# A change to a kernel

A Trainium2 kernel in raw Bass. Each change is traced through the code before it is run; then its result is given, and at the end why.

## The kernel

This version passes the check below. Parts that the changes do not touch are left out, as marked.

~~~python
from contextlib import ExitStack, nullcontext
from math import ceil
import concourse.bass as bass
from concourse import mybir
ALU = mybir.AluOpType
ACT = mybir.ActivationFunctionType
AX_X = mybir.AxisListType.X
F32 = mybir.dt.float32
BF16 = mybir.dt.bfloat16
I32 = mybir.dt.int32
I16 = mybir.dt.int16
F16 = mybir.dt.float16
P = 128
BANK = 512
GROUP = BANK // P
UNROLL = 4
AHEAD = 2
RING = 4
BATCH = 2
WIDE = P + 1
# ... lines 21 to 26 left out
FIRST = 1024
# ... lines 28 to 30 left out
        self.N, self.E, self.D, self.T = nodes, edges, dim, types
        self.tiles = ceil(ceil(edges / P) / (GROUP * UNROLL)) * GROUP * UNROLL
# ... lines 33 to 39 left out
        self.sections = self.ntiles
# ... lines 41 to 48 left out
        self.h, self.base = handle, 0
# ... lines 50 to 52 left out
    def __init__(self, e, i, groups, turn=None, rates=None, spare=None, unroll=UNROLL, turns=1):
        self.e, self.i, self.groups, self.turn, self.unroll, self.turns = e, i, groups, turn, unroll, turns
# ... lines 55 to 72 left out
    def wait_ge(self, *pairs, apart=False):
        values = []
        for s, f in pairs:
            if f(self.i) <= 0:
                assert f(self.last()) <= 0
                continue
            rate = f(self.i + self.unroll) - f(self.i)
            if self.turn is None or rate == 0:
                values.append((s, s.at(f(self.i))))
                continue
            r = self.spare[self.used % len(self.spare)]
            self.used += 1
            self.e.reg_add(r, self.rates[rate], s.at(f(self.i)) - rate)
            values.append((s, r))
        if apart and self.turn is not None:
            s, f = pairs[-1]
            self.e.wait_ge(s.h, s.at(f(self.i)))
        for s, value in values:
            self.e.wait_ge(s.h, value)
# ... lines 92 to 132 left out
def gnn_two_layers(nc, x, src, dst, edge_type, edge_weight, w1, b1, w2, b2, edge_emb, q_w, k_w, out):
# ... lines 134 to 136 left out
    with top:
        def sem(name):
            return Sem(top.enter_context(nc.semaphore(name)))
        def tensor(ctx, name, shape, dt=F32):
            return ctx.enter_context(nc.sbuf_tensor(name, shape, dt))
        def dram(name, shape, dt=F32):
            return nc.dram_tensor(name, shape, dt, kind="Internal").ap()
        banks_used = top.enter_context(nc.psum_tensor("banks", [P, 8, BANK], F32))
        bank = [banks_used[:, i, :] for i in range(8)]
# ... lines 146 to 151 left out
        H = P // 2
# ... lines 153 to 155 left out
        ones = tensor(top, "ones", [P, P])
        column = tensor(top, "column", [P, P])
        row = tensor(top, "row", [P, 1])
# ... lines 159 to 163 left out
        with nc.Block() as block:
            @block.gpsimd
            def _(e):
                e.memset(ones[:, :], 1.0)
                e.iota(column[:, :], [[1, P]], base=0, channel_multiplier=0,
                       allow_small_or_imprecise_dtypes=True).then_inc(s_iota.h, 1)
                e.iota(row[:, :], [[1, 1]], base=0, channel_multiplier=1,
                       allow_small_or_imprecise_dtypes=True).then_inc(s_iota.h, 1)
            @block.vector
            def _(e):
                e.wait_ge(s_iota.h, 2)
                e.tensor_scalar(ident[:, :], column[:, :], row[:, 0:1], None, ALU.is_equal).then_inc(s_consts.h, 1)
                e.tensor_scalar(below[:, :], column[:, :], row[:, 0:1], None, ALU.is_lt)
                e.tensor_scalar(above[:, :], column[:, :], row[:, 0:1], None, ALU.is_gt)
                e.tensor_scalar(row_half[:, :], row[:, :], float(z.T), float(-z.T), ALU.is_ge, ALU.mult).then_inc(s_consts.h, 1)
                e.tensor_scalar(step_to_next[:, :], column[0:H, 0:H], -1.0, row[0:H, 0:1], ALU.add, ALU.is_equal).then_inc(s_consts.h, 1)
                e.wait_ge(s_consts.h, 3)
                e.tensor_tensor(row_half[:, :], row_half[:, :], row[:, :], ALU.add)
# ... lines 182 to 195 stand in the diff
            for b in range(blocks):
                mm = e.transpose(bank[b // GROUP][:, b % GROUP * P:b % GROUP * P + P], columns[:, b * P:b * P + P], ident[:, :])
# ... lines 198 to 200 left out
        def vector_turned(e, to, blocks, s):
            for b in of_engine("vector", blocks):
                n = min(GROUP, blocks - b)
                e.tensor_copy(to[:, b:b + n, :], block_of_bank(b, n)).then_inc(s.h, 1)
        def scalar_turned(e, to, blocks, s):
            for b in of_engine("scalar", blocks):
                n = min(GROUP, blocks - b)
                e.activation(to[:, b:b + n, :], block_of_bank(b, n), ACT.Copy).then_inc(s.h, 1)
# ... lines 209 to 212 left out
        class Keys:
            def __init__(self, ctx, name, key_of, only=always, key_at=None):
# ... lines 215 to 223 left out
                low, high, key = self.low, self.high, self.key
                s_blank, s_loaded, s_split = (sem(f"{name}_s_{n}") for n in ("blank", "loaded", "split"))
                s_across, s_turned, s_kept = (sem(f"{name}_s_{n}") for n in ("across", "turned", "kept"))
                copies = turned_count(z.tblocks)
                with ExitStack() as tmp:
                    raw = tensor(tmp, f"{name}_raw", [P, z.tiles], I32)
                    upper = tensor(tmp, f"{name}_upper", [P, z.tiles], I32)
                    turned = tensor(tmp, f"{name}_turned", [P, z.tblocks, P])
                    with nc.Block() as block:
                        @block.gpsimd
                        def _(e):
                            with self.only(e, "gpsimd"):
                                e.memset(raw[:, :], z.N).then_inc(s_blank.h, 1)
                        @block.sync
                        def _(e):
                            with self.only(e, "sync"):
                                e.wait_ge(s_blank.h, 1)
                                load_edges(e, raw, key_of, s_loaded)
# ... lines 242 to 246 left out
                        def _(e):
                            with self.only(e, "vector"):
# ... lines 249 to 255 stand in the diff
                                e.wait_ge(s_split.h, 4)
                                e.tensor_scalar(raw[:, :], raw[:, :], P - 1, None, ALU.bitwise_and).then_inc(s_split.h, 1)
                                e.tensor_copy(high[:, 0:z.tiles], upper[:, :]).then_inc(s_split.h, 1)
                                e.wait_ge(s_split.h, 6)
                                e.tensor_copy(low[:, 0:z.tiles], raw[:, :]).then_inc(s_split.h, 1)
# ... lines 261 to 287 left out
            def vector_hist(self, s):
                if s.live(0):
                    cols = bass.ds(s.at(lambda i: GROUP * i), GROUP)
                    s.wait_ge((self.s_hist, done(2)))
                    self.hot_low_to(s.e, self.hot_low[:, s.slot(0, 2), :, :], cols)
                    self.hot_high_to(s.e, s.slot(0, 2), cols).then_inc(self.s_hot.h, 1)
# ... lines 294 to 314 left out
        def sort_edges(keys, other_of, third_of, third_dt, to, raw=None):
            name, low, high, key, hot_high, only = keys.name, keys.low, keys.high, keys.key, keys.hot_high, keys.only
# ... lines 317 to 321 left out
            s_empty, s_carried, s_filled = (sem(f"{name}_s_{n}") for n in ("empty", "carried", "filled"))
            with ExitStack() as ctx:
# ... lines 324 to 368 left out
                waste = tensor(ctx, f"{name}_waste", [P, 2, GROUP, P])
                rank = tensor(ctx, f"{name}_rank", [P, 2, GROUP])
                base = tensor(ctx, f"{name}_base", [P, 2, GROUP])
# ... lines 372 to 382 left out
                def vector_place(s):
# ... lines 384 to 401 left out
                    if s.live(0):
                        g2, g4 = s.slot(0, 2), s.slot(0, UNROLL)
                        cols = bass.ds(s.at(lambda i: GROUP * i), GROUP)
# ... lines 405 to 409 left out
                def scalar_table(s):
                    e = s.e
                    if s.live(1):
                        g2 = s.slot(1, 2)
                        for t in range(GROUP):
                            s.wait_ge((s_step, lambda i, t=t: GROUP * (i - 1) + t), (s_look, done(3)))
                            e.activation(table[:, g2, t, :], bank[0][0:H, 0:P], ACT.Copy).then_inc(s_table.h, 1)
                    if s.live(0):
                        g4 = s.slot(0, UNROLL)
                        s.wait_ge((sp_scatter[g4], ring_count(UNROLL, UNROLL, 16 * GROUP)))
                        e.activation(load[:, g4, :, :].rearrange("p t w -> p (t w)"),
                                     words[:, :, :].rearrange("p k w -> p (k w)")[:, bass.ds(s.at(lambda i: 4 * GROUP * i), 4 * GROUP)],
                                     ACT.Copy).then_inc(s_load.h, 1)
# ... lines 423 to 433 left out
                def pool_scatter(s):
                    if s.live(3):
                        g4 = s.slot(3, UNROLL)
                        s.wait_ge((s_math, done(3, 4)), (s_load, done(3)), apart=True)
                        for t in range(GROUP):
                            s.e.indirect_dma_start(out=to, out_offset=bass.IndirectOffsetOnAxis(ap=place_to[:, g4, t:t + 1], axis=0),
                                                   in_=load[:, g4, t, :], in_offset=None).then_inc(sp_scatter[g4].h, 16)
                with nc.Block() as block:
                    @block.sync
                    def _(e):
                        with only(e, "sync"):
                            e.wait_ge(s_empty.h, 5)
                            load_edges(e, raw_other, other_of, s_carried)
                            load_edges(e, raw_third, third_of, s_carried)
                            pipeline(e, f"{name}_ps", sync_rows, z.groups, UNROLL, (UNROLL,))
                    @block.vector
                    def _(e):
# ... lines 451 to 457 stand in the diff
                    @block.scalar
                    def _(e):
                        with only(e, "scalar"):
                            e.activation(words[:, 0:z.tiles, 1], key[:, 0:z.tiles], ACT.Copy).then_inc(s_empty.h, 1)
# ... lines 462 to 469 left out
                    def _(e):
                        with only(e, "gpsimd"):
                            e.memset(raw_other[:, :], 0).then_inc(s_empty.h, 1)
                            pipeline(e, f"{name}_pp", pool_scatter, z.groups, UNROLL, (UNROLL, GROUP * UNROLL))
                            for s in sp_scatter:
                                e.wait_ge(s.h, 16 * z.tiles // UNROLL)
        def wide(a):
            return a.unsqueeze(2).to_broadcast([P, z.sections, z.D])
        def vector_norm(e, v, tmp, col, eps, s_norm, s_root):
            e.tensor_reduce(col[:, :], v[:, :, :], AX_X, ALU.add).then_inc(s_norm.h, 1)
# ... lines 480 to 486 left out
            e.tensor_reduce(col[:, :], tmp, AX_X, ALU.add).then_inc(s_norm.h, 1)
# ... lines 488 to 502 left out
        s_copy_idx, s_taken, s_acc, s_rt = sem("s_copy_idx"), sem("s_taken"), sem("s_acc"), sem("s_rt")
# ... lines 504 to 507 left out
        def pool_rows(e, name, rows, idx, of, s_free):
            def batch(b):
                for t in range(BATCH * GROUP):
                    g = b * BATCH + t // GROUP
                    e.indirect_dma_start(out=rows[:, g, t % GROUP, :], out_offset=None, in_=of,
                                         in_offset=bass.IndirectOffsetOnAxis(ap=idx[:, b, t:t + 1], axis=0)).then_inc(sp_tail[g].h, 16)
            for b in range(2):
                e.wait_ge(s_copy_idx.h, s_copy_idx.at(b + 1))
                batch(b)
            freed, copied = e.alloc_register(f"freed_{name}"), e.alloc_register(f"copied_{name}")
            e.reg_mov(freed, s_free.at(BATCH))
            e.reg_mov(copied, s_copy_idx.at(3))
            with e.Fori(0, z.slot_groups // BATCH // 2 - 1):
                for b in range(2):
                    e.wait_ge(s_free.h, s_free.at(BATCH))
                    e.wait_ge(s_free.h, freed)
                    e.wait_ge(s_copy_idx.h, copied)
                    batch(b)
                    e.reg_add(freed, freed, BATCH)
# ... lines 527 to 536 stand in the diff
                    .then_inc(s_copy_idx.h, 1)
        def load_sections(s, e_type, at_section, most, lag):
            _, values = nc.values_load_multi_w_load_instructions(
                at_section[0:1, bass.ds(s.at(lambda i: GROUP * (i - lag)), GROUP)], engines=[e_type],
                min_val=0, max_val=most, skip_runtime_bounds_check_because="a count of sections")
            return values
        S = z.sections
# ... lines 544 to 548 left out
        with ExitStack() as ctx:
# ... lines 550 to 552 left out
            picker = tensor(ctx, "picker", [P, 2 * P], BF16)
            before = tensor(ctx, "before", [P, P], BF16)
            above_half = tensor(ctx, "above_half", [P, P], BF16)
# ... lines 556 to 562 stand in the diff
                lower = tensor(tmp, "sort_lower", [P, all_cols], I32)
                type_at = tensor(tmp, "sort_type_at", [P, all_cols])
                zeros = tensor(tmp, "sort_zeros", [P, z.slot_rows], I32)
                weigh = tensor(tmp, "sort_weigh", [2, 1])
# ... lines 567 to 589 stand in the diff
                        e.tensor_scalar(before[:, :], column[:, :], row[:, 0:1], float(P), ALU.add, ALU.is_ge)
                        e.tensor_copy(above_half[:, :], above[:, :])
                        e.memset(ones_short[:, :], 1.0)
# ... lines 593 to 599 stand in the diff
                        e.tensor_scalar(pay[:, 0, :], dst_raw[:, :], float(FIRST), None, ALU.add)
                        e.wait_ge(s_parts.h, 5)
                        e.tensor_copy(sec_of[:, :], upper[:, :])
                        e.tensor_copy(head_low[:, :], lower[:, :])
                        e.tensor_tensor(pay[:, 1, :], type_at[:, :], lower[:, :], ALU.add)
            others = tensor(ctx, "l0_others", [P, z.slot_tiles + BATCH * GROUP], I32)
# ... lines 606 to 608 left out
            unsorted = tensor(ctx, "unsorted", [1, 1], I32)
            w1_sb, w2_sb = tensor(ctx, "w1_sb", [P, P]), tensor(ctx, "w2_sb", [P, P])
            b1_sb, b2_sb = tensor(ctx, "b1_sb", [P, 1]), tensor(ctx, "b2_sb", [P, P])
# ... lines 612 to 618 stand in the diff
            sp_rows, s_cast, s_across, s_put = sem("l0_sp_rows"), sem("l0_s_cast"), sem("l0_s_across"), sem("l0_s_put")
            with ExitStack() as tmp:
                start = tensor(tmp, "start", [H, 2])
# ... lines 622 to 626 left out
                tile_no = tensor(tmp, "l0_tile_no", [H, z.slot_tiles])
                reached = tensor(tmp, "l0_reached", [H, z.slot_tiles])
# ... lines 629 to 642 stand in the diff
                    border = tensor(counting, "border", [P, H + 1])
                    pad_width, pad_left = divmod(beyond_edges, P)
                    pad_key = tensor(counting, "pad_key", [P, pad_width], I32)
                    pad_zero = tensor(counting, "pad_zero", [P, pad_width], I32)
# ... lines 647 to 657 stand in the diff
                            e.iota(base_no[:, :], [[P * P, z.sblocks]], base=0, channel_multiplier=P,
# ... lines 659 to 669 stand in the diff
                                e.dma_start(agg[0:odd_rows, full, :], x[full * P:z.N, :]).then_inc(s_given.h, 16)
                            for sb, a in ((w1_sb[:, :], w1), (w2_sb[:, :], w2), (b1_sb[:, :], b1.unsqueeze(1)), (b2_sb[:, :], b2.partition_broadcast(P))):
                                e.dma_start(sb, a).then_inc(s_given.h, 16)
# ... lines 673 to 724 stand in the diff
                            e.tensor_scalar(ti[:, 1:2], ti[:, 0:1], 7, None, ALU.arith_shift_right).then_inc(s_reach.h, 1)
                            e.wait_ge(s_reach.h, 3)
                            e.tensor_copy(tiles_in[:, :], ti[:, 1:2]).then_inc(s_reach.h, 1)
                            e.wait_ge(s_start.h, 2)
                            e.tensor_tensor(first_tile[:, :], bank[6][0:H, 1:2], beyond[:, :], ALU.add).then_inc(s_reach.h, 1)
                            e.wait_ge(s_reach.h, 5)
                            e.scalar_tensor_tensor(shift[:, 0:1], first_tile[:, :], float(-P), start[:, 0:1], ALU.mult, ALU.add).then_inc(s_reach.h, 1)
                            e.wait_ge(s_begin.h, 2)
                            e.tensor_scalar(reached[:, :], tile_no[:, :], first_tile[:, 0:1], None, ALU.is_ge).then_inc(s_reach.h, 1)
                            e.wait_ge(s_start.h, 3)
                            e.tensor_copy(shift[:, 1:2], bank[6][0:H, 2:3]).then_inc(s_reach.h, 1)
                            e.wait_ge(s_sect.h, 1)
                            e.wait_ge(s_begin.h, 3)
                            e.tensor_tensor(first_edge[:, :], bank[4][:, 0:z.sblocks], base_no[:, :], ALU.add).then_inc(s_sect.h, 1)
                            for k, a in enumerate(stretches):
                                e.tensor_scalar(section[:, stretch(a)], bank[k][:, 0:stretch(a).stop - a], -1.0, None, ALU.add).then_inc(s_sect.h, 1)
                            e.wait_ge(s_sect.h, 2 + len(stretches))
                            e.tensor_scalar(at_wide[:, :], section[0:1, :], float(WIDE), None, ALU.mult)
# ... lines 743 to 754 stand in the diff
                            e.matmul(bank[6][0:H, 2:3], step_to_next[:, :], shift[:, 0:1], start=True, stop=True).then_inc(s_start.h, 1)
                            e.wait_ge(s_reach.h, 8)
                            for b in range(z.sblocks):
                                mm = e.matmul(bank[4][:, b:b + 1], reached[:, b * P:(b + 1) * P], shift[:, 1:2], start=True, stop=True)
                            for k, a in enumerate(stretches):
                                mm = e.matmul(bank[k][:, 0:stretch(a).stop - a], ones[0:H, :], reached[:, stretch(a)], start=True, stop=True)
# ... lines 761 to 774 left out
                with nc.Block() as block:
                    @block.gpsimd
                    def _(e):
                        with if_unsorted(e, "gpsimd", wanted=0):
                            for w, array in enumerate(d_rows):
                                to = rows_in[:, w, :, :] if w < 2 else rows_in[:, w, :, :].bitcast(F32)
                                for b in range(z.sblocks):
                                    e.indirect_dma_start(out=to[:, b, :], out_offset=None, in_=row_of(array, w),
                                                         in_offset=bass.IndirectOffsetOnAxis(ap=first_edge[:, b:b + 1], axis=0)).then_inc(sp_rows.h, 16)
                            e.wait_ge(sp_rows.h, 16 * 3 * z.sblocks)
                    @block.vector
                    def _(e):
                        with if_unsorted(e, "vector", wanted=0):
# ... lines 788 to 791 left out
                            for _, b, n in put_banks(0):
                                cols = slice(b * P, (b + n) * P)
# ... lines 794 to 805 left out
                    def _(e):
                        with if_unsorted(e, "tensor", wanted=0):
                            for w in range(3):
# ... lines 809 to 811 left out
                                of = rows_f[:, w, :, :] if w < 2 else rows_in[:, w, :, :].bitcast(F32)
# ... lines 813 to 841 left out
            counts = tensor(ctx, "counts", [H, z.tblocks])
            inner = ExitStack()
            idx = tensor(inner, "l0_idx", [P, 2, BATCH * GROUP], I32)
# ... lines 845 to 848 left out
            IN = 2 * IN_BLOCK
# ... lines 850 to 863 left out
            in_row = tensor(inner, "in_row", [P, GROUP, H], F16)
# ... lines 865 to 869 left out
            s_carry, s_split, s_carried, s_rank, s_own, s_spot = (sem(f"sort_s_{n}") for n in ("carry", "split", "carried", "rank", "own", "spot"))
# ... lines 871 to 877 left out
            TAG, RANK, LAY = 0, IN_BLOCK + 5, IN + 5
# ... lines 879 to 888 left out
            def vector_tag(s):
                e = s.e
                if s.live(TAG, z.sort_groups):
                    cols = bass.ds(s.at(lambda i: GROUP * i), GROUP)
# ... lines 893 to 963 left out
            def tensor_rank(s):
                e, lag = s.e, RANK - 1
                if s.live(lag, z.sort_groups):
# ... lines 967 to 970 left out
                    cols = ring_at(s, lag, S)
# ... lines 972 to 985 left out
            def vector_where(s):
                e = s.e
                if s.begins_block(LAY) and s.live(LAY, z.sort_groups):
                    k = s.block(LAY)
                    cols = slice(k % 2 * P, k % 2 * P + P)
# ... lines 991 to 1007 left out
            def vector_paid(s):
                if s.live(LAY, z.sort_groups):
                    cols = bass.ds(s.at(lambda i: GROUP * (i - LAY)), GROUP)
# ... lines 1011 to 1015 left out
            def scalar_column(s):
                e = s.e
                if s.live(LAY, z.sort_groups):
# ... lines 1019 to 1021 left out
                    for t in range(GROUP):
                        last = e.activation(apart[:, t, :], spread[:, :], ACT.Abs,
                                            bias=spot_left[:, bass.ds(s.at(lambda i, t=t: GROUP * ((i - LAY) % IN) + t), 1)])
# ... lines 1025 to 1048 left out
            def vector_l0(s):
                e = s.e
                if s.live(3):
                    q = load_sections(s, mybir.EngineType.DVE, at_wide, (z.sections - 1) * WIDE, 3)
                    s.wait_ge((s_acc, done(3)), (s_taken, lambda i: GROUP * (i - 3)))
                    for t in range(GROUP):
                        if t:
                            s.wait_ge((s_taken, lambda i, t=t: GROUP * (i - 3) + t))
                        to = acc[:, bass.ds(q[t], P)]
                        e.tensor_tensor(to, to, bank[s.slot(3, 2)][:, t * P:t * P + P], ALU.add).then_inc(s_taken.h, 1)
# ... lines 1059 to 1094 left out
            with nc.Block() as block:
                @block.sync
                def _(e):
                    sync_sort(e)
                @block.gpsimd
                def _(e):
# ... lines 1101 to 1106 stand in the diff
                    e.memset(counts[:, :], 0.0)
                    e.memset(head_counts[:, :], 0.0)
                    e.tensor_copy(from_psum, column[:, :]).then_inc(s_column.h, 1)
# ... lines 1110 to 1116 left out
            s_copy_idx.base += z.slot_groups // BATCH + 1
            for s in (s_rt, s_acc):
                s.base += z.slot_groups
            s_taken.base += z.slot_tiles
# ... lines 1121 to 1125 left out
            s_biased, s_norm, s_norm_root, s_stored = (sem(f"l0_s_{n}") for n in ("biased", "norm", "root", "stored"))
# ... lines 1127 to 1149 left out
            def scalar_net(s):
                if s.live(0):
                    w = tiles_of(s.i) * P
                    s.wait_ge((s_turn, done(0)), (s_w1, done(2)))
                    s.e.activation(turned[:, s.i % 2, 0:w], bank[s.i % 2][:, 0:w], ACT.Copy).then_inc(s_turned.h, 1)
# ... lines 1155 to 1234 left out
            def pool_runs(e):
# ... lines 1236 to 1238 left out
                for k in range(K):
                    e.indirect_dma_start(out=run_words[:, k, :], out_offset=None, in_=blocks.unsqueeze(1),
                                         in_offset=bass.IndirectOffsetOnAxis(ap=fetch[:, k:k + 1], axis=0)).then_inc(sp_fetch.h, 16)
# ... lines 1242 to 1279 left out
        others = tensor(top, "tails_of_slots", [P, z.slot_tiles + BATCH * GROUP], I32)
# ... lines 1281 to 1287 left out
        s_given, s_clear, s_emb, s_kept = (sem(f"slot_s_{n}") for n in ("given", "clear", "emb", "kept"))
# ... lines 1289 to 1304 left out
            left = tensor(ctx, "left", [P, z.D])
# ... lines 1306 to 1421 left out
        s_qturn, s_qturned, s_q, s_qt = (sem(f"q_s_{n}") for n in ("turn", "turned", "q", "qt"))
# ... lines 1423 to 1431 left out
        for hop in range(HOPS):
            with ExitStack() as ctx:
# ... lines 1434 to 1629 left out
                def vector_nodes(e):
# ... lines 1631 to 1634 left out
                    e.tensor_reduce(norm[:, :], square, AX_X, ALU.add).then_inc(s_node.h, 1)
# ... lines 1636 to 1653 left out
                with nc.Block() as block:
# ... lines 1655 to 1666 left out
                    def _(e):
                        pool_rows(e, f"hop{hop}", tails, idx, node_rows, s_rt)
# ... lines 1669 to 1674 left out
                    def _(e):
                        tensor_q(e)
# ... lines 1677 to 1682 stand in the diff
                        e.activation(norm[:, :], norm[:, :], ACT.Sqrt).then_inc(s_root.h, 1)
                s_copy_idx.base += z.slot_groups // BATCH + 1
                for s in (s_oht, s_rel, s_copied) if first else (s_copied,):
                    s.base += z.slot_groups
                for s in (s_rt, s_rtt, s_rts, s_kw, s_th, s_att, s_et, s_ets, s_acc, s_low, s_fall, s_fade):
                    s.base += z.slot_groups
                s_stepped.base += 2 * z.slot_groups
                for s in (s_taken, s_min, s_exp):
                    s.base += z.slot_tiles
                for s in s_row:
                    s.base += (16 if first else 32) * z.slot_groups // UNROLL
                for s in s_win:
                    s.base += 16 * z.slot_tiles // UNROLL
# ... lines 1696 to 1701 left out
        with ExitStack() as tmp:
            col49 = tensor(tmp, "col_last", [P, z.sections])
            with nc.Block() as block:
                @block.sync
                def _(e):
                    e.wait_ge(s_norm.h, s_norm.at(8))
                    e.dma_start(out[0:full * P, :].rearrange("(t p) d -> p t d", p=P), result[:, 0:full, :]).then_inc(s_stored.h, 16)
                    if odd_rows:
                        e.dma_start(out[full * P:z.N, :], result[0:odd_rows, full, :]).then_inc(s_stored.h, 16)
# ... lines 1711 to 1719 left out
def kernel(**inputs):
# ... lines 1721 to 1730 left out
    shape = inputs["x"].shape
# ... lines 1732 to 1735 left out
~~~

## The check

Each version is built for the chip and then run in the instruction-level simulator with its race detector on. The run must end, and the outputs must be finite and agree with the reference within bounds. A version can fail by a data race, a semaphore race, a deadlock, NaN or inf, wrong values, a read of memory that it has not written, or a refusal by the build. The simulator fills memory that was never written with NaN and refuses most reads of bytes that still belong to an earlier tile.

## Change 1, to the kernel above

~~~diff
--- before.py
+++ after.py
@@ -182,14 +182,20 @@
                 e.tensor_tensor(step_to_next[:, :], ident[0:H, 0:H], step_to_next[:, :], ALU.subtract)
         def edge_rows(skip):
             whole_rows, left = divmod(z.E - skip, z.tiles)
-            return whole_rows, left, (2 if left else 1) * 16
+            shared = whole_rows // 16 * 16
+            return shared, whole_rows, left, 16 * (1 + (whole_rows > shared) + (left > 0))
         def load_edges(e, to, array, s, skip=0):
-            whole_rows, left, _ = edge_rows(skip)
-            e.dma_start(to[0:whole_rows, :],
-                        array[skip:skip + whole_rows * z.tiles].rearrange("(p k) -> p k", k=z.tiles)).then_inc(s.h, 16)
+            shared, whole_rows, left, _ = edge_rows(skip)
+            for a, b in ((0, shared), (shared, whole_rows)):
+                if b > a:
+                    e.dma_start(to[a:b, :], array[skip + a * z.tiles:skip + b * z.tiles].rearrange("(p k) -> p k", k=z.tiles)).then_inc(s.h, 16)
             if left:
                 e.dma_start(to[whole_rows:whole_rows + 1, 0:left],
                             array[skip + whole_rows * z.tiles:z.E].unsqueeze(0)).then_inc(s.h, 16)
+        def blank_rest(e, to, value, skip=0):
+            _, whole_rows, left, _ = edge_rows(skip)
+            assert whole_rows == P - 1 and left
+            return e.memset(to[P - P // 4:P, left:z.tiles], value)
         def of_engine(name, blocks):
             return [b for b in range(0, blocks, GROUP) if ("vector" if b % (2 * GROUP) else "scalar") == name]
         def turn_blocks(e, columns, blocks, s):
@@ -249,7 +255,7 @@
                                 e.memset(key[:, :], float(z.N)).then_inc(s_split.h, 1)
                                 e.memset(high[:, :], -1.0).then_inc(s_split.h, 1)
                                 e.memset(low[:, z.tiles:], 0.0)
-                                e.wait_ge(s_loaded.h, edge_rows(0)[2])
+                                e.wait_ge(s_loaded.h, edge_rows(0)[3])
                                 e.wait_ge(s_split.h, 2)
                                 e.tensor_copy(key[:, 0:z.tiles], raw[:, :]).then_inc(s_split.h, 1)
                                 e.tensor_scalar(upper[:, :], raw[:, :], 7, None, ALU.arith_shift_right).then_inc(s_split.h, 1)
@@ -451,7 +457,7 @@
                         with only(e, "vector"):
                             e.memset(raw_third[:, :], 0).then_inc(s_empty.h, 1)
                             e.memset(words[:, 0:z.tiles, 3], 1.0).then_inc(s_empty.h, 1)
-                            e.wait_ge(s_carried.h, 2 * edge_rows(0)[2])
+                            e.wait_ge(s_carried.h, 2 * edge_rows(0)[3])
                             e.tensor_copy(words[:, 0:z.tiles, 0], raw_other[:, :]).then_inc(s_empty.h, 1)
                             e.tensor_copy(words[:, 0:z.tiles, 2], raw_third[:, :]).then_inc(s_empty.h, 1)
                             pipeline(e, f"{name}_pv", vector_place, z.groups, UNROLL + 2, (UNROLL, 16, 16 * GROUP))
@@ -527,10 +533,10 @@
                     e.reg_add(copied, copied, 1)
             e.free_register(freed)
             e.free_register(copied)
+        def first_idx(e, others, idx):
+            for b in range(2):
+                e.activation(idx[:, b, :], others[:, b * BATCH * GROUP:(b + 1) * BATCH * GROUP], ACT.Copy).then_inc(s_copy_idx.h, 1)
         def scalar_idx(s, others, idx, s_free):
-            if s.turn is None and s.i == 0:
-                for b in range(2):
-                    s.e.activation(idx[:, b, :], others[:, b * BATCH * GROUP:(b + 1) * BATCH * GROUP], ACT.Copy).then_inc(s_copy_idx.h, 1)
             if s.i and s.live(0) and s.i % BATCH == 0:
                 s.wait_ge((s_free, done(1)))
                 s.e.activation(idx[:, (s.i // BATCH + 1) % 2, :], others[:, bass.ds(s.at(lambda i: GROUP * (i + BATCH)), BATCH * GROUP)], ACT.Copy)\
@@ -556,7 +562,7 @@
             ones_short = tensor(ctx, "ones_short", [P, P], BF16)
             two = tensor(ctx, "two", [2, P], BF16)
             spread = tensor(ctx, "spread", [P, SPREAD])
-            s_void, s_edges, s_parts, s_zeros = (sem(f"sort_s_{n}") for n in ("void", "edges", "parts", "zeros"))
+            s_void, s_edges, s_parts, s_zeros, s_tails = (sem(f"sort_s_{n}") for n in ("void", "edges", "parts", "zeros", "tails"))
             with ExitStack() as tmp:
                 src_raw, dst_raw, type_raw = (tensor(tmp, f"sort_{n}", [P, all_cols], I32) for n in ("src", "dst", "type"))
                 upper = tensor(tmp, "sort_upper", [P, all_cols], I32)
@@ -567,23 +573,23 @@
                 with nc.Block() as block:
                     @block.gpsimd
                     def _(e):
-                        e.memset(src_raw[:, :], P * H).then_inc(s_void.h, 1)
-                        e.memset(dst_raw[:, :], -FIRST).then_inc(s_void.h, 1)
-                        e.memset(type_raw[:, :], -FIRST // P).then_inc(s_void.h, 1)
                         e.memset(zeros[:, :], 0).then_inc(s_void.h, 1)
                         e.iota(spread[:, :], [[1, SPREAD]], base=0, channel_multiplier=0,
                                allow_small_or_imprecise_dtypes=True)
                     @block.sync
                     def _(e):
-                        e.wait_ge(s_void.h, 3)
+                        e.wait_ge(s_tails.h, 6)
                         for to, of in ((src_raw, src), (dst_raw, dst), (type_raw, edge_type)):
                             load_edges(e, to[:, 0:z.tiles], of, s_edges)
-                        e.wait_ge(s_void.h, 4)
+                        e.wait_ge(s_void.h, 1)
                         e.dma_start(slots.rearrange("(p k) -> p k", p=P), zeros[:, :]).then_inc(s_zeros.h, 16)
                         e.dma_start(blocks[z.tblocks * block_words:].unsqueeze(0), zeros[0:1, 0:SPREAD]).then_inc(s_zeros.h, 16)
                         e.wait_ge(s_zeros.h, 32)
                     @block.vector
                     def _(e):
+                        for to, value in ((src_raw, P * H), (dst_raw, -FIRST), (type_raw, -FIRST // P)):
+                            blank_rest(e, to, value).then_inc(s_tails.h, 1)
+                            e.memset(to[:, z.tiles:], value).then_inc(s_tails.h, 1)
                         e.tensor_scalar(weigh[:, :], row[0:2, :], -float(P - 1), float(P), ALU.mult, ALU.add).then_inc(s_parts.h, 1)
                         e.tensor_scalar(picker[:, 0:P], column[:, :], float(P - 1), None, ALU.is_equal)
                         e.memset(picker[:, P:], 0.0)
@@ -593,7 +599,8 @@
                         e.tensor_scalar(row_words[:, :], row[:, :], float(SPREAD), None, ALU.mult)
                         e.wait_ge(s_parts.h, 1)
                         e.tensor_scalar(two[:, :], ones[0:2, :], weigh[:, 0:1], None, ALU.mult).then_inc(s_parts.h, 1)
-                        e.wait_ge(s_edges.h, 3 * edge_rows(0)[2])
+                        e.wait_ge(s_edges.h, 3 * edge_rows(0)[3])
+                        e.wait_ge(s_tails.h, 6)
                         e.tensor_scalar(upper[:, :], src_raw[:, :], 7, None, ALU.arith_shift_right).then_inc(s_parts.h, 1)
                         e.tensor_scalar(lower[:, :], src_raw[:, :], P - 1, None, ALU.bitwise_and).then_inc(s_parts.h, 1)
                         e.tensor_scalar(type_at[:, :], type_raw[:, :], float(P), float(FIRST), ALU.mult, ALU.add).then_inc(s_parts.h, 1)
@@ -612,7 +619,9 @@
             d_rows = [dram(f"linear_{n}", (z.slot_tiles * P,), dt) for n, dt in (("key", I32), ("other", I32), ("weight", F32))]
             assert (z.slot_tiles * P - z.E) % P and (z.slot_tiles * P - z.E) > P
             beyond_edges = z.slot_tiles * P - z.E
-            s_blank, s_loaded, s_in, s_given = (sem(f"l0_s_{n}") for n in ("blank", "loaded", "in", "given"))
+            s_blank, s_loaded, s_given = (sem(f"l0_s_{n}") for n in ("blank", "loaded", "given"))
+            s_ins = [sem(f"l0_s_in{w}") for w in range(3)]
+            s_corner, s_later = sem("l0_s_corner"), sem("l0_s_later")
             s_falls, s_fell, s_less, s_lessa, s_lessv = (sem(f"l0_s_{n}") for n in ("falls", "fell", "less", "lessa", "lessv"))
             s_start, s_begin = (sem(f"l0_s_{n}") for n in ("start", "begin"))
             s_reach, s_sect = (sem(f"l0_s_{n}") for n in ("reach", "sect"))
@@ -629,14 +638,18 @@
                 section = tensor(tmp, "section", [P, z.slot_tiles])
                 base_no = tensor(tmp, "base_no", [P, z.sblocks])
                 first_edge = tensor(tmp, "first_edge", [P, z.sblocks], I32)
-                on_vector = range(1, z.sections // 2 + 1)
-                on_scalar = range(z.sections // 2 + 1, z.sections)
                 with ExitStack() as counting:
                     raw = tensor(counting, "raw", [P, z.tiles], I32)
                     after = tensor(counting, "after", [P, z.tiles], I32)
                     key = tensor(counting, "key", [P, z.tiles])
                     following = tensor(counting, "following", [P, z.tiles])
-                    waste = tensor(counting, "waste", [P, 4, z.tiles])
+                    waste = tensor(counting, "waste", [H, 2, z.tiles])
+                    border_rows = tensor(counting, "border_rows", [H, 2, z.tiles], I32)
+                    limit = tensor(counting, "limit", [H, 2])
+                    row_first = tensor(counting, "row_first", [H, 2])
+                    row_at = tensor(counting, "row_at", [H, 2], I32)
+                    in_row = tensor(counting, "row_less", [H, 2])
+                    sp_border = [sem(f"l0_sp_border{w}") for w in range(2)]
                     all_ones = tensor(counting, "all_ones", [P, z.tiles])
                     falls = tensor(counting, "falls", [P, 1])
                     less = tensor(counting, "less", [P, H + 1])
@@ -647,11 +660,9 @@
                     with nc.Block() as block:
                         @block.gpsimd
                         def _(e):
-                            e.memset(raw[:, :], z.N).then_inc(s_blank.h, 1)
-                            e.memset(after[:, :], z.N).then_inc(s_blank.h, 1)
                             e.memset(pad_key[:, :], 1 << 20).then_inc(s_blank.h, 1)
                             e.memset(pad_zero[:, :], 0).then_inc(s_blank.h, 1)
-                            e.iota(border[:, :], [[-P, H + 1]], base=0, channel_multiplier=0,
+                            e.iota(border[:, :], [[P, H + 1]], base=0, channel_multiplier=0,
                                    allow_small_or_imprecise_dtypes=True).then_inc(s_begin.h, 1)
                             e.iota(tile_no[:, :], [[1, z.slot_tiles]], base=0, channel_multiplier=0,
                                    allow_small_or_imprecise_dtypes=True).then_inc(s_begin.h, 1)
@@ -659,11 +670,18 @@
                                    allow_small_or_imprecise_dtypes=True).then_inc(s_begin.h, 1)
                             e.memset(others[:, z.slot_tiles:], 0)
                             e.memset(agg[:, z.sections - 1, :], 0.0).then_inc(s_begin.h, 1)
+                            e.wait_ge(s_ins[0].h, 64)
+                            e.wait_ge(s_less.h, 5)
+                            for w in range(2):
+                                e.indirect_dma_start(out=border_rows[:, w, :], out_offset=None, in_=d_rows[0].unsqueeze(1),
+                                                     in_offset=bass.IndirectOffsetOnAxis(ap=row_at[:, w:w + 1], axis=0)).then_inc(sp_border[w].h, 16)
+                            for w in range(2):
+                                e.wait_ge(sp_border[w].h, 16)
                         @block.sync
                         def _(e):
-                            e.wait_ge(s_blank.h, 2)
+                            e.wait_ge(s_corner.h, 2)
                             load_edges(e, raw, dst, s_loaded)
-                            load_edges(e, after, dst, s_loaded, skip=1)
+                            load_edges(e, after, dst, s_later, skip=1)
                             e.wait_ge(s_begin.h, 4)
                             e.dma_start(agg[:, 0:full, :], x[0:full * P, :].rearrange("(t p) d -> p t d", p=P)).then_inc(s_given.h, 16)
                             if odd_rows:
@@ -673,52 +691,49 @@
                             e.wait_ge(s_given.h, 16 * (6 if odd_rows else 5))
                         @block.scalar
                         def _(e):
-                            whole_rows, left, counts = edge_rows(0)
-                            e.wait_ge(s_blank.h, 4)
-                            for to, of, pad in zip(d_rows, (dst, src, edge_weight), (pad_key, pad_zero, pad_zero)):
-                                e.dma_start(to[0:whole_rows * z.tiles].rearrange("(p k) -> p k", k=z.tiles),
-                                            of[0:whole_rows * z.tiles].rearrange("(p k) -> p k", k=z.tiles)).then_inc(s_in.h, 16)
-                                if left:
-                                    e.dma_start(to[whole_rows * z.tiles:z.E].unsqueeze(0), of[whole_rows * z.tiles:z.E].unsqueeze(0)).then_inc(s_in.h, 16)
+                            even = z.E // P * P
+                            e.wait_ge(s_blank.h, 2)
+                            for to, of, pad, s_in in zip(d_rows, (dst, src, edge_weight), (pad_key, pad_zero, pad_zero), s_ins):
+                                e.dma_start(to[0:even].rearrange("(p k) -> p k", p=P), of[0:even].rearrange("(p k) -> p k", p=P)).then_inc(s_in.h, 16)
+                                e.dma_start(to[even:z.E].unsqueeze(0), of[even:z.E].unsqueeze(0)).then_inc(s_in.h, 16)
                                 fill = pad[:, :].bitcast(F32) if of is edge_weight else pad[:, :]
                                 e.dma_start(to[z.E:z.E + P * pad_width].rearrange("(p k) -> p k", p=P), fill).then_inc(s_in.h, 16)
                                 e.dma_start(to[z.E + P * pad_width:].rearrange("(p k) -> p k", k=1), fill[0:pad_left, 0:1]).then_inc(s_in.h, 16)
-                            e.wait_ge(s_less.h, 2)
-                            e.wait_ge(s_begin.h, 1)
-                            for k, s in enumerate(on_scalar):
-                                if k > 1:
-                                    e.wait_ge(s_lessa.h, k - 1)
-                                e.activation(waste[:, 2 + k % 2, :], key[:, :], ACT.Sign, bias=border[:, s:s + 1], accum_out=less[:, s:s + 1]).then_inc(s_lessa.h, 1)
-                            e.wait_ge(s_in.h, 3 * (counts + 32))
+                            for s_in in s_ins:
+                                e.wait_ge(s_in.h, 64)
                         @block.vector
                         def _(e):
+                            blank_rest(e, raw, z.N).then_inc(s_corner.h, 1)
+                            blank_rest(e, after, z.N, skip=1).then_inc(s_corner.h, 1)
                             e.memset(all_ones[:, :], 1.0)
-                            e.memset(less[:, 0:1], 0.0)
-                            e.memset(less[:, z.sections:], float(z.tiles))
                             e.tensor_scalar(beyond[:, :], row[0:H, 0:1], float(z.sections), SKIP, ALU.is_ge, ALU.mult)
+                            e.tensor_scalar(limit[:, 0:1], row[0:H, 0:1], float(P), None, ALU.mult)
+                            e.tensor_scalar(limit[:, 1:2], row[0:H, 0:1], float(P), float(P), ALU.mult, ALU.add)
                             e.wait_ge(s_begin.h, 1)
-                            e.tensor_scalar(border[:, :], border[:, :], 0.5, None, ALU.add).then_inc(s_less.h, 1)
-                            e.wait_ge(s_loaded.h, edge_rows(0)[2] + edge_rows(1)[2])
+                            e.wait_ge(s_loaded.h, edge_rows(0)[3])
                             e.tensor_copy(key[:, :], raw[:, :]).then_inc(s_less.h, 1)
+                            e.wait_ge(s_less.h, 1)
+                            e.tensor_scalar(less[:, :], border[:, :], key[:, 0:1], None, ALU.is_gt).then_inc(s_less.h, 1)
+                            e.wait_ge(s_later.h, edge_rows(1)[3])
                             e.tensor_copy(following[:, :], after[:, :]).then_inc(s_falls.h, 1)
+                            e.wait_ge(s_start.h, 1)
+                            e.tensor_scalar(row_first[:, :], bank[5][0:H, 0:2], -1.0, 0.0, ALU.add, ALU.max).then_inc(s_less.h, 1)
+                            e.wait_ge(s_less.h, 3)
+                            e.tensor_scalar(row_first[:, :], row_first[:, :], float(z.tiles), None, ALU.mult).then_inc(s_less.h, 1)
+                            e.wait_ge(s_less.h, 4)
+                            e.tensor_copy(row_at[:, :], row_first[:, :]).then_inc(s_less.h, 1)
                             e.wait_ge(s_falls.h, 1)
-                            e.wait_ge(s_less.h, 2)
                             e.tensor_tensor(following[:, :], key[:, :], following[:, :], ALU.is_gt).then_inc(s_falls.h, 1)
-                            for k, s in enumerate(on_vector):
-                                if k > 1:
-                                    e.wait_ge(s_lessv.h, k - 1)
-                                e.scalar_tensor_tensor(waste[:, k % 2, :], key[:, :], float(P * s), all_ones[:, :], ALU.is_lt, ALU.mult,
-                                                              accum_out=less[:, s:s + 1]).then_inc(s_lessv.h, 1)
-                                if s == 1:
-                                    e.wait_ge(s_falls.h, 2)
-                                    e.tensor_reduce(falls[:, :], following[:, :], AX_X, ALU.max).then_inc(s_falls.h, 1)
+                            e.wait_ge(s_falls.h, 2)
+                            e.tensor_reduce(falls[:, :], following[:, :], AX_X, ALU.max).then_inc(s_falls.h, 1)
+                            for w in range(2):
+                                e.wait_ge(sp_border[w].h, 16)
+                                e.scalar_tensor_tensor(waste[:, w, :], border_rows[:, w, :], limit[:, w:w + 1], all_ones[0:H, :], ALU.is_lt, ALU.mult,
+                                                       accum_out=in_row[:, w:w + 1]).then_inc(s_lessv.h, 1)
                             e.wait_ge(s_fell.h, 1)
                             e.tensor_scalar(unsorted[:, :], bank[6][0:1, 0:1], 1.0, None, ALU.is_ge)
-                            e.wait_ge(s_lessa.h, len(on_scalar))
-                            cols = slice(on_scalar.start, on_scalar.stop)
-                            e.tensor_scalar(less[:, cols], less[:, cols], -0.5, 0.5 * z.tiles, ALU.mult, ALU.add).then_inc(s_less.h, 1)
-                            e.wait_ge(s_start.h, 1)
-                            e.tensor_copy(start[:, :], bank[5][0:H, 0:2]).then_inc(s_reach.h, 1)
+                            e.wait_ge(s_lessv.h, 2)
+                            e.tensor_tensor(start[:, :], row_first[:, :], in_row[:, :], ALU.add).then_inc(s_reach.h, 1)
                             e.wait_ge(s_reach.h, 1)
                             e.tensor_scalar(ti[:, 0:1], start[:, 1:2], start[:, 0:1], float(P - 1), ALU.subtract, ALU.add).then_inc(s_reach.h, 1)
                             e.wait_ge(s_reach.h, 2)
@@ -743,12 +758,11 @@
                             e.memset(acc[:, :], 0.0)
                         @block.tensor
                         def _(e):
+                            e.wait_ge(s_less.h, 2)
+                            e.matmul(bank[5][0:H, 0:1], less[:, 0:H], ones[:, 0:1], start=True, stop=True)
+                            e.matmul(bank[5][0:H, 1:2], less[:, 1:H + 1], ones[:, 0:1], start=True, stop=True).then_inc(s_start.h, 1)
                             e.wait_ge(s_falls.h, 3)
                             e.matmul(bank[6][0:1, 0:1], falls[:, :], ones[:, 0:1], start=True, stop=True).then_inc(s_fell.h, 1)
-                            e.wait_ge(s_lessv.h, len(on_vector))
-                            e.wait_ge(s_less.h, 3)
-                            e.matmul(bank[5][0:H, 0:1], less[:, 0:H], ones[:, 0:1], start=True, stop=True)
-                            e.matmul(bank[5][0:H, 1:2], less[:, 1:H + 1], ones[:, 0:1], start=True, stop=True).then_inc(s_start.h, 1)
                             e.wait_ge(s_reach.h, 4)
                             e.matmul(bank[6][0:H, 1:2], above[0:H, 0:H], tiles_in[:, :], start=True, stop=True).then_inc(s_start.h, 1)
                             e.wait_ge(s_reach.h, 6)
@@ -1101,6 +1115,7 @@
                     pool_rows(e, "l0", rows, idx, x, s_rt)
                 @block.scalar
                 def _(e):
+                    first_idx(e, others, idx)
                     phases(e, "ga", scalar_l0, z.slot_groups, steps, (UNROLL, 16 * GROUP))
                 @block.vector
                 def _(e):
@@ -1677,6 +1692,7 @@
                         pipeline(e, f"he{hop}", tensor_hop, z.slot_groups, deep, (UNROLL, GROUP * UNROLL, 16 * GROUP))
                     @block.scalar
                     def _(e):
+                        first_idx(e, others, idx)
                         scalar_q(e)
                         pipeline(e, f"ha{hop}", scalar_hop, z.slot_groups, deep, (UNROLL, GROUP * UNROLL, 32))
                         e.wait_ge(s_node.h, s_node.at(8))
~~~

### Trace

1. The diff in order.
- `edge_rows`/`load_edges`: rows 0..shared, shared..whole_rows and the tail become separate DMAs; the count is at index 3.
- `blank_rest`: new memset of partitions 96..127, columns `left:z.tiles`.
- Keys and `sort_edges`: waits use `[3]`.
- `first_idx`: replaces the step-0 branch of `scalar_idx`, touching `idx` and `s_copy_idx`.
- Sort block: pool memsets replaced by vector ones; `s_tails`.
- Counting block: `s_ins`, `s_corner`, `s_later`; new `border_rows`, `limit`, `row_first`, `row_at`, `in_row`, `sp_border`. Counting over all keys becomes a count over row heads plus a gather of two border rows. Banks 5 and 6 are written in the other order.
- The l0 and hop scalar blocks call `first_idx`.

2. Edge counts. With whole_rows = 127, `shared` = 112. The three DMAs are 112 rows, 15 rows and one row of `left`, so the total is 48, and `16 * (1 + 1 + 1)` = 48. For the sort arrays 3 × 48 = 144. `s_carried` receives two loads, 96. Every wait asks for the full total of its semaphore, so an early partial count cannot satisfy it.

3. Does `blank_rest` leave bytes unwritten? Rows 0..126 are fully loaded, row 127 takes columns 0..left-1, and the memset covers its remainder. Partition 96 is a quadrant start. It overlaps loaded rows 96..126, so order matters: sync waits `s_corner` 2 or `s_tails` 6, all increments of those memsets. In the sort block `to[:, z.tiles:]` covers the extra columns. The assertion `whole_rows == P - 1 and left` depends on E, which is not printed; for skip=1 it needs left of at least 2. Nothing printed decides it.

4. Sort block waits. `s_void` now has one increment, from `zeros`, and sync waits 1. Vector waits 144 and then `s_tails` 6 before reading `src_raw`. This orders both the DMA bytes and the memset bytes.

5. DRAM copies. `even = z.E // P * P`; the older assertion `(z.slot_tiles * P - z.E) % P` makes E % 128 nonzero, so `[even:E]` is not empty. There are four DMAs per array and each `s_ins[w]` reaches 64. The ranges [0,even), [even,E), [E,E+128·pad_width) and the rest are disjoint. `s_blank` now has the two pad memsets, and scalar waits 2.

6. Are the new counts equal to the old starts on sorted keys? `less[p,s]` = (128s > key[p,0]). Bank 5 column 0 sums s = 0..63 and column 1 sums s = 1..64. Let c be the sum; row max(c-1,0) is the last row whose head is below the border, every earlier row is wholly below it, and every later row has none. So start = row·tiles + in-row count.
- s = 0: c = 0, row 0, no key below 0, start 0.
- A middle s, c = 40: row 39, start 39·tiles plus the keys below 128s.
- s ≥ sections: c = 128, row 127, and the gathered row holds `left` edges followed by `1 << 20`, so start = E.

7. Step 6 differs from the old code, where `less[:, z.sections:]` was `z.tiles` and the start was 128·tiles. Does this move anything? It changes `tiles_in` of the last real section. Later rows add SKIP through `beyond`, so `reached` does not use them, and rows before are unaffected because `first_tile` sums earlier sections. The last section's own `first_tile` and shift depend on its own start, which is unchanged. Tiles beyond its end still gather padding at t·128 + start − 128·first_tile, never above the array end. No number that reaches the gather changes.

8. Sortedness test. `following` at row 127, column left-1 is N, which no real key exceeds; pads compare N > N, false. For unsorted edges the new starts are not true counts. The printed counting block turns them into `at_wide`, which the printed `vector_l0` reads outside any `if_unsorted`; whether omitted lines rewrite it for unsorted edges is not seen; the printed fast path runs only under `wanted=0`, and `sort_edges` has Keys' own histogram.

9. Vector chain. `s_less`: key copy 1, less 2, row_first 3, product 4, row_at 5. The wait for 1 precedes `key[:, 0:1]` as a pointer scalar; 3 precedes the in-place product; 4 precedes `row_at`. The Trainium skill warns that a same-engine read after write needs a semaphore. `limit` and `all_ones` carry no increment, but they precede the key copy on the strict FIFO vector queue and its count is waited for, as are later ones. `in_row` is read after `s_lessv` 2, and `start` after `s_reach` 1. `border` is read after `s_begin` 1.

10. PSUM. Tensor waits `s_less` 2 and writes bank 5; vector waits `s_start` 1 and reads it. Bank 6 column 0 is written after `s_falls` 3 and read after `s_fell` 1. The next write to bank 6 waits `s_reach` 4, later in vector order than that read. No two engines share a bank at once.

11. Gather. Pool waits `s_ins[0]` 64, so keys and pads have landed, and `s_less` 5, so `row_at` exists. Destination is [64, tiles] from a unit-row source, the form of the existing `run_words` gather from `blocks.unsqueeze(1)`. The last index 127·tiles reaches 128·tiles at most; that lies inside slot_tiles·128, given that slots hold all the edge tiles plus section padding, a formula not printed. Each gather has its own semaphore, waited for at 16 by vector before the read. Integers are read by vector and converted to fp32; `1 << 20` is below 2^24.

12. Could this cycle? Vector blanks, sync loads, vector reaches `s_less` 2, tensor gives `s_start` 1, vector gives `s_less` 5, pool gathers. Meanwhile vector gives `s_falls` 3 before waiting for the border rows. Pool's `s_begin` increments all precede its new waits, so sync's `s_begin` 4 does not hang. Scalar needs only pad memsets. The graph has no loop.

13. Space. `waste` goes from 4 to 2 row-lengths and `border_rows` adds 2: equal bytes. The four small tiles hold 32 bytes of data per partition.

14. `first_idx`. Two increments on scalar precede the pipelines, and pool waits 1 then 2, as before. `others` comes from earlier blocks. Moving before `scalar_q` shifts no total, so the base additions remain right. Both printed `pool_rows` blocks received the call.

15. No fault is found. The riskiest new access is the pool gather of `border_rows` from `d_rows[0]`; `e.wait_ge(s_ins[0].h, 64)` and `e.wait_ge(s_less.h, 5)` close it on the input side and `e.wait_ge(sp_border[w].h, 16)` on the output side. Residual doubt lies in the E assertion and in the use of starts for unsorted input. The forecast is that the version passes.

Verdict before the run: it passes the check (chance of passing: 84 in 100).

### Result

The version passed the check.

## Why change 1 passed

A near version failed with a data race:

~~~text
RaceCondition: Serialization hazard (Pool instruction with Q7 core 6 writing SBUF partitions 96-111 then Pool instruction with Q7 core 0 writing SBUF partitions 96-111): the earlier instruction is Pool instruction #9 and engine Pool is only synchronized with Pool instructions through #8 when the current instruction issues; two Q7 cores both reading, or both writing, the same 16 SBUF partitions at the same time can corrupt data and hang the Pool engine (seen on trn2 hardware). Make the Pool engine wait for the earlier instruction's completion before it issues the current one.
Earlier instruction:
[cut]
~~~

From that version to this one (the hunks that bear on the fault; 6 others are left out):

~~~diff
--- before.py
+++ after.py
@@ -196,6 +196,4 @@
             _, whole_rows, left, _ = edge_rows(skip)
             assert whole_rows == P - 1 and left
-            if to.shape[1] > z.tiles:
-                e.memset(to[:, z.tiles:], value)
             return e.memset(to[P - P // 4:P, left:z.tiles], value)
         def of_engine(name, blocks):
@@ -576,7 +574,4 @@
                     @block.gpsimd
                     def _(e):
-                        blank_rest(e, src_raw, P * H).then_inc(s_void.h, 1)
-                        blank_rest(e, dst_raw, -FIRST).then_inc(s_void.h, 1)
-                        blank_rest(e, type_raw, -FIRST // P).then_inc(s_void.h, 1)
                         e.memset(zeros[:, :], 0).then_inc(s_void.h, 1)
                         e.iota(spread[:, :], [[1, SPREAD]], base=0, channel_multiplier=0,
@@ -584,8 +579,8 @@
                     @block.sync
                     def _(e):
-                        e.wait_ge(s_void.h, 3)
+                        e.wait_ge(s_tails.h, 6)
                         for to, of in ((src_raw, src), (dst_raw, dst), (type_raw, edge_type)):
                             load_edges(e, to[:, 0:z.tiles], of, s_edges)
-                        e.wait_ge(s_void.h, 4)
+                        e.wait_ge(s_void.h, 1)
                         e.dma_start(slots.rearrange("(p k) -> p k", p=P), zeros[:, :]).then_inc(s_zeros.h, 16)
                         e.dma_start(blocks[z.tblocks * block_words:].unsqueeze(0), zeros[0:1, 0:SPREAD]).then_inc(s_zeros.h, 16)
@@ -593,4 +588,7 @@
                     @block.vector
                     def _(e):
+                        for to, value in ((src_raw, P * H), (dst_raw, -FIRST), (type_raw, -FIRST // P)):
+                            blank_rest(e, to, value).then_inc(s_tails.h, 1)
+                            e.memset(to[:, z.tiles:], value).then_inc(s_tails.h, 1)
                         e.tensor_scalar(weigh[:, :], row[0:2, :], -float(P - 1), float(P), ALU.mult, ALU.add).then_inc(s_parts.h, 1)
                         e.tensor_scalar(picker[:, 0:P], column[:, :], float(P - 1), None, ALU.is_equal)
@@ -660,6 +661,4 @@
                         @block.gpsimd
                         def _(e):
-                            blank_rest(e, raw, z.N).then_inc(s_blank.h, 1)
-                            blank_rest(e, after, z.N, skip=1).then_inc(s_blank.h, 1)
                             e.memset(pad_key[:, :], 1 << 20).then_inc(s_blank.h, 1)
                             e.memset(pad_zero[:, :], 0).then_inc(s_blank.h, 1)
@@ -681,7 +680,7 @@
                         @block.sync
                         def _(e):
-                            e.wait_ge(s_blank.h, 2)
+                            e.wait_ge(s_corner.h, 2)
                             load_edges(e, raw, dst, s_loaded)
-                            load_edges(e, after, dst, s_loaded, skip=1)
+                            load_edges(e, after, dst, s_later, skip=1)
                             e.wait_ge(s_begin.h, 4)
                             e.dma_start(agg[:, 0:full, :], x[0:full * P, :].rearrange("(t p) d -> p t d", p=P)).then_inc(s_given.h, 16)
@@ -701,7 +700,10 @@
                                 e.dma_start(to[z.E:z.E + P * pad_width].rearrange("(p k) -> p k", p=P), fill).then_inc(s_in.h, 16)
                                 e.dma_start(to[z.E + P * pad_width:].rearrange("(p k) -> p k", k=1), fill[0:pad_left, 0:1]).then_inc(s_in.h, 16)
-                            e.wait_ge(s_in.h, 3 * 64)
+                            for s_in in s_ins:
+                                e.wait_ge(s_in.h, 64)
                         @block.vector
                         def _(e):
+                            blank_rest(e, raw, z.N).then_inc(s_corner.h, 1)
+                            blank_rest(e, after, z.N, skip=1).then_inc(s_corner.h, 1)
                             e.memset(all_ones[:, :], 1.0)
                             e.tensor_scalar(beyond[:, :], row[0:H, 0:1], float(z.sections), SKIP, ALU.is_ge, ALU.mult)
~~~

The easiest place to break was the engine of the corner memset. `blank_rest` writes `to[P - P // 4:P, left:z.tiles]`, so its operand starts at partition 96.

In the near version Pool ran it. There `e.memset(to[:, z.tiles:], value)` starts at partition 0, so core 6 writes 96-111. The corner memset directly after it starts at 96, so core 0 writes 96-111. No wait stood between them. The message reports exactly that pattern of cores. It does not name the instructions, so this pair is likely rather than shown.

The rule comes from the message: two Q7 cores must not both write the same 16 partitions unless Pool waits for the earlier instruction. The hazard is real on trn2.

The passing version calls `blank_rest(e, to, value).then_inc(s_tails.h, 1)` in the vector block, and the `raw` and `after` corners go there too with `s_corner`. The printed Pool memsets and iotas that remain all start at partition 0, which keeps the core map constant. Sync then waits `s_tails` 6 or `s_corner` 2 before its loads overwrite rows 96 to 126. The three sort arrays give two increments each, hence 6.

The trace in hindsight. The forecast was right. Steps 3 and 4 carried it for these memsets: they tie each one to the loads through `s_tails` 6 and `s_corner` 2. The trace never asked why the corner memset sits on the vector engine, nor compared start partitions of neighbouring Pool instructions, so the near version's risk was passed over. The recount holds: 48 per load, 144 for three, 64 per `s_ins`, 32 bytes of data in four small tiles. Step 8 (whether `at_wide` is rewritten when unsorted), step 11 (the size formula) and step 14 (where `others` is filled) rested on left-out lines, and step 3 on E, which is not printed. The pass settles the E assertion and the gather bounds for the tested shape. Whether unsorted input was exercised is not shown.

To carry over. When a Pool memset is narrowed to start at a nonzero partition, compare its start with those of the Pool instructions around it that no wait or drain separates from it: different Q7 cores may then write the same 16 partitions, which needs a wait for the earlier instruction or an explicit drain, or another engine for the memset.
